# A change to a kernel

A Trainium2 kernel in raw Bass. Each change is traced through the code before it is run; then its result is given, and at the end why.

## The kernel

This version passes the check below. Parts that the changes do not touch are left out, as marked.

~~~python
from contextlib import ExitStack
import concourse.bass as bass
from concourse import mybir
F32 = mybir.dt.float32
F16 = mybir.dt.float16
I32 = mybir.dt.int32
ALU = mybir.AluOpType
ACT = mybir.ActivationFunctionType
AX_X = mybir.AxisListType.X
P = 128
NODES = 64
E = 8
HID = 512
CH = HID // P
LAYERS = 3
QUAD = 4
GT = 4
# ... lines 18 to 23 stand in the diff
PS = AS * WS
EPS = 1e-5
BIG = 3.0e38
def flat(ap):
    return ap.rearrange("p a b -> p (a b)")
def wait_from(eng, sem, value):
    if not isinstance(value, int) or value > 0:
        eng.wait_ge(sem, value)
def turns(eng, n, step):
    step(0)
    with eng.Fori(1, n) as i:
        step(i)
def program(nc, ins, out):
    TOK = ins["x"].shape[0] * NODES
    NT = TOK // P
# ... lines 39 to 60 stand in the diff
        ones = sb("ones", [P, P], F16)
        ones16 = sb("ones16", [1, P], F16)
        hold = sb("hold", [P, 1], F32)
        mhalf = sb("mhalf", [P, GT], F32)
# ... lines 65 to 70 stand in the diff
        gru_b = sb("gru_b", [P, 5], F32)
        b2rows = sb("b2rows", [1, 2, 2, E * P], F16)
        relbias = sb("relbias", [1, 2, 2 * P], F16)
        gate_b = sb("gate_b", [P, 2, E], F32)
        S = sb("S", [P, NT, E], F32)
        prob = sb("prob", [P, 2, NT], F32)
        pos = sb("pos", [P, 2, NT], I32)
# ... lines 78 to 81 left out
        banks = [ctx.enter_context(nc.psum_tensor(f"bank{i}", [P, 512], F32)) for i in range(8)]
        dma_sems = [ctx.enter_context(nc.semaphore(f"indexed{i}")) for i in range(8)]
        zeroed = ctx.enter_context(nc.semaphore("slots_zeroed"))
        phase(nc, setup, ins, locals())
        phase(nc, first_norm, locals())
# ... lines 87 to 97 stand in the diff
    had = list(nc.free_semaphores)
    run(nc, *args)
    used = sorted(had[:had.index(nc.free_semaphores[0])])
    if not used:
        return
    with nc.Block() as block:
        @block.gpsimd
        def _(pool):
            first = used[0]
            for a, b in zip(used, used[1:] + [None]):
                if b != a + 1:
                    pool.sem_clear(range(first, a + 1))
                    first = b
def setup(nc, ins, k):
    X, ADJ, MASK = k["X"], k["ADJ"], k["MASK"]
    banks, VT, NT, NBLK = k["banks"], k["VT"], k["NT"], k["NBLK"]
    ident, identf = k["ident"], k["identf"]
    with ExitStack() as ctx:
        def sb(name, shape, dt):
            return ctx.enter_context(nc.sbuf_tensor(name, shape, dt))
        def sem(name):
            return ctx.enter_context(nc.semaphore(name))
        V = sb("V", [P, P], F32)
        SM = sb("SM", [P, 15, P], F32)
        ST = sb("ST", [P, 12, P], F32)
        b2f = sb("b2f", [1, 2, E * P], F32)
# ... lines 124 to 142 stand in the diff
                sp.dma_start(dst, src).then_inc(loaded, 16)
                nsmall[0] += 16
            rows = lambda a: a.rearrange("e (c p) -> (e c) p", p=P)
            small(V[0:32, :], rows(ins["L0_ffn_b1"]))
# ... lines 147 to 163 left out
            small(gbf[:, 0, :], ins["L0_ffn_bg"].rearrange("(a e) -> a e", a=1).to_broadcast([P, E]))
            small(gbf[:, 1, :], ins["L1_ffn_br"].rearrange("(a e) -> a e", a=1).to_broadcast([P, E]))
            sp.dma_start(X[:, :, :], k["x_v"]).then_inc(x_loaded, 16)
            sp.wait_ge(x_loaded, 16)
# ... lines 168 to 174 stand in the diff
            pool.memset(k["ones"][:, :], 1.0)
# ... lines 176 to 181 stand in the diff
            pool.affine_select(out=k["before"][:, :], in_=k["before"][:, :], compare_op=ALU.is_ge, fill=1.0,
                               base=0, pattern=[[-1, P]], channel_multiplier=1).then_inc(consts, 1)
            for e in range(E):
                pool.memset(k["revidx"][:, e:e + 1], float(E - e)).then_inc(pchain, 1)
            pool.memset(MASK[:, :, :], 0.0).then_inc(mask_zero, 1)
# ... lines 187 to 196 stand in the diff
            pe.wait_ge(loaded, NSMALL)
            pe.wait_ge(vchain, 1)
            pe.transpose(banks[0][:, 0:k["NV"]], V[0:k["NV"], :], identf[0:k["NV"], 0:k["NV"]]).then_inc(small_ps, 1)
# ... lines 200 to 211 left out
        def _(dve):
            done = [0]
# ... lines 214 to 252 left out
            for h in range(2):
                part = slice(h * NODES, (h + 1) * NODES)
                dve.tensor_scalar(MASK[part, :, part], ADJ[part, :, :], 0, None, ALU.not_equal)
def tile_of(buf, t):
    return flat(buf[:, bass.ds(t, 1), :])
def tiles_of(buf, t, n):
    return buf[:, bass.ds(t, n), :]
def passes(pe, out, lhs, rhs, start, stop):
    pe.matmul(out, lhs(0), rhs(0), start=start, stop=False, skip_group_check=True)
    pe.matmul(out, lhs(0), rhs(1), start=False, stop=False, skip_group_check=True)
    return pe.matmul(out, lhs(1), rhs(0), start=False, stop=stop, skip_group_check=True)
# ... lines 264 to 289 left out
    def step(s, j):
        for d, do in stages:
            if not isinstance(s, int) or 0 <= s - d < n:
                do(s - d, (j - d) % ring)
# ... lines 294 to 301 left out
def first_norm(nc, k):
    X, ROWS, NG = k["X"], k["ROWS"], k["NG"]
    with ExitStack() as ctx:
        def sb(name, shape):
            return [ctx.enter_context(nc.sbuf_tensor(f"n_{name}{p}", shape, F32)) for p in range(2)]
        norm, st, mv, rstd = sb("norm", [P, GT, P]), sb("st", [P, GT, 6]), sb("mv", [P, GT, 2]), sb("rstd", [P, GT])
        lns = [ctx.enter_context(nc.semaphore("n_" + n)) for n in ("stats", "aggr", "var", "rstd", "norm")]
        hi, lo = (ctx.enter_context(nc.semaphore("n_" + n)) for n in ("hi", "lo"))
        block = ctx.enter_context(nc.Block())
        @block.vector
        def _(dve):
            def stats(g, p):
                part_norm(dve, k, lambda q: tile_of(X, GT * g + q), st[p], mv[p], lns, g + 1)
            def norms(g, p):
                wait_from(dve, hi, g - 1)
                finish_norm(dve, lambda q: tile_of(X, GT * g + q), lambda q: norm[p][:, q, :], mv[p], rstd[p], lns, g + 1)
            def los(g, p):
                dve.wait_ge(hi, g + 1)
                rows = tiles_of(ROWS, GT * g, GT)
                lo_part(dve, rows[:, :, P:2 * P], norm[p][:, :, :], rows[:, :, 0:P]).then_inc(lo, 1)
            staggered(dve, NG, 2, [(0, stats), (2, los), (1, norms)])
        @block.scalar
        def _(act):
            def his(g, p):
                act.wait_ge(lns[4], g + 1)
                act.activation(tiles_of(ROWS, GT * g, GT)[:, :, 0:P], norm[p][:, :, :], ACT.Copy, scale=AS).then_inc(hi, 1)
            staggered(act, NG, 2, [(0, his)])
        @block.gpsimd
        def _(pool):
            staggered(pool, NG, 2, [(0, lambda g, p: root(pool, k, mv[p], rstd[p], lns, g + 1))])
def gated_graph(nc, k):
    X, MASK, ROWS, WHH, WIH = k["X"], k["MASK"], k["ROWS"], k["WHH"], k["WIH"]
    ident, gru_b, banks = k["ident"], k["gru_b"], k["banks"]
    QUADS = k["NG"] // QUAD
    PER = LAYERS * QUAD
    with ExitStack() as ctx:
        def sb(name, shape, dt):
            return ctx.enter_context(nc.sbuf_tensor(name, shape, dt))
        def sem(name):
            return ctx.enter_context(nc.semaphore("a_" + name))
# ... lines 342 to 344 left out
        H = [sb(f"a_H{p}", [P, GW], F32) for p in four]
        two = range(2)
# ... lines 347 to 350 left out
        N = [sb(f"a_N{j}", [P, GW], F32) for j in two]
# ... lines 352 to 355 left out
        agg_ps, agg_hi, agg_lo, r_ps, z_ps, n_ps, r_sb, z_sb, y_sb = (
            sem(n) for n in ("agg_ps", "agg_hi", "agg_lo", "r_ps", "z_ps", "n_ps", "r_sb", "z_sb", "y_sb"))
        t1, t2, n_sb, u_sb, zh_sb, h_new, h_hi, h_lo = (
            sem(n) for n in ("t1", "t2", "n_sb", "u_sb", "zh_sb", "h_new", "h_hi", "h_lo"))
        tok_ps, tok_sb = sem("tok_ps"), sem("tok_sb")
# ... lines 361 to 364 left out
        def quads(eng, step):
            def quad(it):
                for s in range(PER):
                    step(PER * it + s, it, s // QUAD, s % QUAD)
            turns(eng, QUADS, quad)
        def has(m):
# ... lines 371 to 376 stand in the diff
                wait_from(pe, r_sb, n)
                passes(pe, BR[:, :], lambda s: WHH[:, s, 0:P], lambda s: hT[p][:, s, :], True, False)
                wait_from(pe, t1, n)
                passes(pe, BH[:, :], lambda s: WHH[:, s, 2 * P:], lambda s: hT[p][:, s, :], True, True)
                wait_from(pe, y_sb, n)
# ... lines 382 to 399 left out
            def turn_over(dst, p):
                for s in range(2):
                    for q in range(GT):
                        i = pe.transpose(dst[:, s, q * P:(q + 1) * P], hT[p][:, s, q * P:(q + 1) * P], ident[:, :])
                return i
# ... lines 405 to 468 left out
            def step(m, it, l, p):
                if l:
                    back(2 * QUAD * it + QUAD * (l - 1) + p + 1, p)
                else:
                    begin(QUAD * it + p, p)
                if has(m - 2):
                    new(m - 2, p % 2)
                act.wait_ge(agg_ps, m + 1)
                act.activation(agg[p % 2][:, 0, :], AG[p % 2][:, :], ACT.Copy).then_inc(agg_hi, 1)
                if has(m - 2):
                    hi(m - 2, (p - 2) % QUAD)
                if has(m - 1):
                    gates(m - 1, (p - 1) % 2)
# ... lines 482 to 515 left out
            def lo(n, p):
                dve.wait_ge(h_hi, n + 1)
                dve.tensor_tensor(hT[p][:, 1, :], H[p][:, :], hT[p][:, 0, :], ALU.subtract).then_inc(h_lo, 1)
            def step(m, it, l, p):
                if l == 0:
                    if has(m - PER):
                        end(QUAD * (it - 1) + p, p)
                    begin(QUAD * it + p, p)
                if has(m - 2):
                    state(m - 2, p % 2, (p - 2) % QUAD)
                dve.wait_ge(agg_hi, m + 1)
                dve.tensor_tensor(agg[p % 2][:, 1, :], AG[p % 2][:, :], agg[p % 2][:, 0, :], ALU.subtract)\
                    .then_inc(agg_lo, 1)
                if has(m - 2):
                    lo(m - 2, (p - 2) % QUAD)
                if has(m - 1):
                    inner(m - 1, (p - 1) % 2)
# ... lines 533 to 541 left out
        def _(pool):
            def step(m, it, l, p):
                if l == 0:
                    pool.wait_ge(start_H, QUAD * it + p + 1)
                pool.wait_ge(z_sb, m + 1)
                pool.tensor_tensor(Z[p % 2][:, :], Z[p % 2][:, :], H[p][:, :], ALU.mult).then_inc(zh_sb, 1)
            quads(pool, step)
def router(nc, k):
    X, ROWS, S, WGATE, NG, ident, banks = k["X"], k["ROWS"], k["S"], k["WGATE"], k["NG"], k["ident"], k["banks"]
    with ExitStack() as ctx:
        def sb(name, shape, dt=F32):
            return [ctx.enter_context(nc.sbuf_tensor(f"s_{name}{p}", shape, dt)) for p in range(2)]
        def sem(name):
            return ctx.enter_context(nc.semaphore("s_" + name))
        norm, st, mv, rstd = sb("norm", [P, GT, P]), sb("st", [P, GT, 6]), sb("mv", [P, GT, 2]), sb("rstd", [P, GT])
        xT = sb("xT", [P, 2, GW], F16)
        lns = [sem(n) for n in ("stats", "aggr", "var", "rstd", "norm")]
        hi, lo, t_ps, hi_T, lo_T, s_ps, score = (sem(n) for n in ("hi", "lo", "t_ps", "hi_T", "lo_T", "s_ps", "score"))
        TB, SC = banks[0:4], banks[4:6]
        block = ctx.enter_context(nc.Block())
        @block.vector
        def _(dve):
# ... lines 564 to 568 left out
            def los(g, p):
                dve.wait_ge(hi, g + 1)
                rows = tiles_of(ROWS, GT * g, GT)
# ... lines 572 to 578 left out
        def _(act):
            def his(g, p):
                act.wait_ge(lns[4], g + 1)
                act.activation(tiles_of(ROWS, GT * g, GT)[:, :, 0:P], norm[p][:, :, :], ACT.Copy, scale=AS).then_inc(hi, 1)
            def turned(g, p):
                act.wait_ge(t_ps, g + 1)
                wait_from(act, s_ps, g - 1)
                for s in range(2):
                    act.activation(xT[p][:, s, :], TB[2 * p + s][:, :], ACT.Copy).then_inc(hi_T, 1)
            staggered(act, NG, 2, [(2, turned), (0, his)])
# ... lines 589 to 608 left out
        def _(pool):
            staggered(pool, NG, 2, [(0, lambda g, p: root(pool, k, mv[p], rstd[p], lns, g + 1))])
def route(nc, k, tag):
    S, prob, pos, owner, revidx, banks = k["S"], k["prob"], k["pos"], k["owner"], k["revidx"], k["banks"]
    NT, NBLK = k["NT"], k["NBLK"]
    with ExitStack() as ctx:
        def sb(name, shape, dt):
            return ctx.enter_context(nc.sbuf_tensor("r" + tag + name, shape, dt))
        def sem(name):
            return ctx.enter_context(nc.semaphore("r" + tag + name))
        top = [sb(f"top{c}", [P, NT], F32) for c in range(2)]
        who = sb("who", [P, NT], F32)
# ... lines 621 to 627 left out
        full = sb("full", [P, E, 16 * 4], F32)
# ... lines 629 to 633 left out
        chain, picked, ranked, iota_done, weighed = (sem(n) for n in ("chain", "picked", "ranked", "iota", "weighed"))
        MAXB = NT * P // BLK
        block = ctx.enter_context(nc.Block())
        @block.gpsimd
# ... lines 638 to 643 stand in the diff
            def link(i):
                done[0] += 1
                i.then_inc(chain, 1)
                dve.wait_ge(chain, done[0])
# ... lines 648 to 700 left out
        def _(pe):
            pe.wait_ge(picked, 1)
            pe.matmul(banks[0][:, 0:NT * E], k["before"][:, :], flat(both[:, :, :]), start=True, stop=True)\
                .then_inc(ranked, 1)
            pe.matmul(banks[1][:, 0:NT * E], k["ones"][:, :], flat(both[:, :, :]), start=True, stop=True)\
                .then_inc(ranked, 1)
        @block.scalar
        def _(act):
# ... lines 709 to 728 stand in the diff
                sp.dma_start(w[:, :, :].rearrange("p s n -> p (s n)"), k["kept"][n]).then_inc(back, 16)
            sp.wait_ge(back, 32)
def scatter_weights(nc, ins, k, sent):
    W1, W2, VT, MASK, ADJ, banks, ident, NT = (k[n] for n in ("W1", "W2", "VT", "MASK", "ADJ", "banks", "ident", "NT"))
    with ExitStack() as ctx:
        def sb(name, shape, dt):
            return ctx.enter_context(nc.sbuf_tensor("w_" + name, shape, dt))
        def sem(name):
            return ctx.enter_context(nc.semaphore("w_" + name))
        N = E * HID
        stage = [sb(f"stage{m}", [P, N], F32) for m in range(2)]
        SPL = sb("SPL", [P, 2, N], F16)
        G = SPL[:, :, :].rearrange("p s n -> p (s n)").bitcast(F32)
        H = N // 2
        OUT = sb("OUT", [P, 2, H], F16)
        few = OUT[:, :, :].rearrange("p s n -> p (s n)")[:, 0:NT * NODES]
# ... lines 745 to 762 stand in the diff
                         ins["L0_ffn_W1"].rearrange("e (c p) d -> p (e c) d", p=P)).then_inc(loaded[0], 16)
            sp.dma_start(stage[1][:, :].rearrange("p (e h) -> p e h", e=E),
                         ins["L0_ffn_W2"].rearrange("e d h -> d e h")).then_inc(loaded[1], 16)
            sp.wait_ge(lo, 1)
            sp.dma_start(stage[0][:, :].rearrange("p (e h) -> p e h", e=E),
                         ins["L1_ffn_W1"].rearrange("e d h -> d e h")).then_inc(loaded[0], 16)
            sp.wait_ge(lo, 2)
            sp.dma_start(stage[1][:, :].rearrange("p (n d) -> p n d", d=P),
                         ins["L1_ffn_W2"].rearrange("e (c p) d -> p (e c) d", p=P)).then_inc(loaded[1], 16)
            for c in range(4):
                sp.wait_ge(lo2, c + 1)
                sp.dma_start(k["kept"][c // 2].rearrange("p (s n) -> p s n", s=2)[:, :, c % 2 * H:(c % 2 + 1) * H],
                             OUT[:, :, :]).then_inc(stored, 16)
# ... lines 776 to 782 stand in the diff
                    act.wait_ge(t_ps, 16)
                act.activation(SPL[:, 0, :], stage[m][:, :], ACT.Copy, scale=WS).then_inc(hi, 1)
                for b in range(16 * m, 16 * m + 16):
                    act.wait_ge(t_ps, b + 1)
                    act.activation(W[:, b // 8 % 2, (b % 8) * 512:(b % 8 + 1) * 512],
                                   banks[4 + b % 4][:, 0:256].bitcast(F16), ACT.Copy).then_inc(t_sb, 1)
# ... lines 789 to 797 left out
        def _(pe):
            for b in range(32):
                if b % 8 == 0:
                    pe.wait_ge(lo, 1 + b // 16)
# ... lines 802 to 809 left out
            for n in range(E * CH):
                i = pe.matmul(banks[0][:, n:n + 1], stage[0][:, n * P:(n + 1) * P],
                              VT[:, k["C_LNB"] + n // CH:k["C_LNB"] + n // CH + 1], start=True, stop=True)
# ... lines 813 to 823 stand in the diff
                    lambda: dve.tensor_tensor(few, few, few, ALU.mult),
                    lambda: dve.tensor_scalar(few, few, 400.0, None, ALU.is_lt))):
                step().then_inc(chain, 1)
                dve.wait_ge(chain, n + 1)
            dve.tensor_reduce(cnt[:, :], few, AX_X, ALU.add).then_inc(counted, 1)
            for m in range(2):
                dve.wait_ge(hi, m + 1)
                part(SPL[:, 1, :], stage[m][:, :], SPL[:, 0, :]).then_inc(lo, 1)
# ... lines 832 to 840 left out
            for c in range(4):
                dve.wait_ge(hi2, c + 1)
                part(OUT[:, 1, :], half_of(c), OUT[:, 0, :]).then_inc(lo2, 1)
            dve.wait_ge(b_ps, 1)
            dve.tensor_tensor(VT[:, k["C_B1B"]:k["C_B1B"] + E * CH], VT[:, k["C_B1B"]:k["C_B1B"] + E * CH],
# ... lines 846 to 899 stand in the diff
                pe.wait_ge(x_loaded[j], 16 * (i + 1))
# ... lines 901 to 926 stand in the diff
                return pe.value_load(owner[0:1, bass.ds(b, 1)], min_val=0, max_val=E - 1)
            turn_over(0, 0, 0)
            up(0, 0, who(0))
# ... lines 930 to 938 stand in the diff
        def _(act):
            def step(b, j, i):
                e = act.value_load(owner[0:1, bass.ds(b, 1)], min_val=0, max_val=E - 1)
                wait_from(act, y_ps, b - RING + 1)
                def hidden(c):
                    act.wait_ge(h_ps, 4 * b + c + 1)
                    wait_from(act, h_lo, 4 * b + c - 3)
                    act.activation(hf[c][:, :], HB[c][:, :], func, bias=VT[:, bass.ds(e * CH + b1_col + c, 1)],
# ... lines 947 to 953 stand in the diff
                    hi(c - 1)
                hi(CH - 1)
            rounds(act, step)
        @block.vector
        def _(dve):
# ... lines 959 to 968 stand in the diff
                if c == 2:
                    turned(1, 1)
                lo(0, 0, c)
# ... lines 972 to 995 stand in the diff
    with ExitStack() as ctx:
        def sb(name, shape, dt):
            return ctx.enter_context(nc.sbuf_tensor("c_" + name, shape, dt))
# ... lines 999 to 1005 stand in the diff
        sg = [sb(f"sg{p}", [P, GT, P], F32) for p in two]
        norm_c, rl = [sb("norm_c", [P, GT, P], F32)] * 2, [sb("rl", [P, GT, P], F32)] * 2
        tok_b, vs = [sb("tok_b", [P, 2, GT, P], F16)] * 2, [sb("vs", [P, 2, GT, P], F16)] * 2
# ... lines 1009 to 1018 left out
        VG = SIG
        VS = sb("VS", [P, 2, 2, P], F16)
# ... lines 1021 to 1027 stand in the diff
            sem(n) for n in ("hi_a", "lo_a", "a_ps", "a_sb", "v_ps", "sg_sb", "val_sb", "v_hi", "v_lo",
                             "rel_ps", "rel_sb", "x_rel"))
        hi_b, lo_b, b_ps, b_sb, score_ps, score, hi_c, lo_c = (
            sem(n) for n in ("hi_b", "lo_b", "b_ps", "b_sb", "score_ps", "score", "hi_c", "lo_c"))
        (rv_set, rows_packed, g_zero, g_clip, g_ps, g_at, g_hg_ps, g_hg, g_bias, g_sum, g_sig, g_val, g_hi, g_ops,
         g_used) = (sem("g_" + n) for n in ("rv", "packed", "zero", "clip", "ps", "at", "hgps", "hg", "bias", "sum",
# ... lines 1034 to 1036 left out
        TAh, TBh = halves(TA), halves(TBk)
# ... lines 1038 to 1040 left out
        def if_general(eng):
            n = eng.value_load(k["general"][0:1, 0:1], min_val=0, max_val=NT * P * NODES)
            return eng.If(n > 0)
        block = ctx.enter_context(nc.Block())
        @block.gpsimd
        def _(pool):
# ... lines 1047 to 1083 stand in the diff
                for s in range(2):
                    for q in range(GT):
                        i = pe.transpose(dst[:, s, q * P:(q + 1) * P], src[:, s, q, :], ident[:, :])
                return i
            def turn_a(g, p):
                pe.wait_ge(lo_a, g + 1)
                turn_over(TAh, tok_a[p]).then_inc(a_ps, 1)
# ... lines 1091 to 1148 left out
        def _(act):
# ... lines 1150 to 1181 left out
            def turned_b(g, p):
                act.wait_ge(b_ps, g + 1)
                wait_from(act, score_ps, g)
                act.activation(flat(xT_b[p][:, :, :]), flat(TBh), ACT.Copy).then_inc(b_sb, 1)
# ... lines 1186 to 1188 left out
                    .then_inc(hi_c, 1)
            staggered(act, NG, 2, [(2, relu), (1, sig), (0, his_a), (1, v_his), (0, turned_a), (1, general),
                                   (2, his_b), (2, turned_b), (2, his_c)])
# ... lines 1192 to 1198 stand in the diff
                for v in two:
                    dve.wait_ge(sg_sb, 2 * g + v + 1)
                    dve.scalar_tensor_tensor(out=val[p][:, 2 * v:2 * v + 2, :], in0=Vv[v][:, :, 0, :], scalar=1 / AS,
# ... lines 1202 to 1205 left out
            def sums(g, p):
                xg = flat(tiles_of(X, GT * g, GT))
                dve.wait_ge(rel_sb, g + 1)
                dve.tensor_tensor(xg, xg, flat(rl[p][:, :, :]), ALU.add).then_inc(x_rel, 1)
# ... lines 1210 to 1219 left out
            def general(g, p):
                with if_general(dve):
# ... lines 1222 to 1224 left out
                    for h in two:
                        part = slice(h * NODES, (h + 1) * NODES)
# ... lines 1227 to 1268 left out
            def los_c(g, p):
                dve.wait_ge(hi_c, g + 1)
                rows = tiles_of(ROWS, GT * g, GT)
                lo_part(dve, rows[:, :, P:2 * P], norm_c[p][:, :, :], rows[:, :, 0:P]).then_inc(lo_c, 1)
            def scores(g, p):
                dve.wait_ge(score_ps, g + 1)
                dve.tensor_tensor(tiles_of(S, GT * g, GT), SC[:, 0:GT * E].rearrange("p (q e) -> p q e", e=E),
                                  k["gate_b"][:, 1:2, :].to_broadcast([P, GT, E]), ALU.add).then_inc(score, 1)
            staggered(dve, NG, 2, [(0, mixture), (1, values), (0, norms_a), (2, sums), (0, los_a), (1, v_los),
                                   (1, general), (2, norms_b), (3, los_c), (2, los_b), (2, norms_c), (3, scores)])
def combine(nc, k):
    NG, X = k["NG"], k["X"]
    RG = 4
# ... lines 1282 to 1314 stand in the diff
    import concourse.bacc as _bacc
    from concourse import mybir as _mybir
# ... lines 1317 to 1325 left out
    shape = inputs["x"].shape
# ... lines 1327 to 1330 left out
~~~

## The check

Each version is built for the chip and then run in the instruction-level simulator with its race detector on. The run must end, and the outputs must be finite and agree with the reference within bounds. A version can fail by a data race, a semaphore race, a deadlock, NaN or inf, wrong values, a read of memory that it has not written, or a refusal by the build. The simulator fills memory that was never written with NaN and refuses most reads of bytes that still belong to an earlier tile.

## Change 1, to the kernel above

~~~diff
--- before.py
+++ after.py
@@ -18,6 +18,8 @@
 GW = GT * P
 BLK = 512
 RING = 3
+XRING = 6
+ROW = 2 * P + 4
 RELS = 39
 AS = 16.0
 WS = 64.0
@@ -39,22 +41,22 @@
     NG = NT // GT
     NBLK = 2 * TOK // BLK + E - 1
     NBLK += -NBLK % RING
-    NZERO = NBLK * BLK // (2 * P)
     x_v = ins["x"].rearrange("(t g) n d -> (g n) t d", g=2)
     out_v = out.rearrange("(t g) n d -> (g n) t d", g=2)
     adj_v = ins["adj"].rearrange("(t g) s n -> (g s) t n", g=2)
     with ExitStack() as ctx:
         def sb(name, shape, dt, c=ctx):
             return c.enter_context(nc.sbuf_tensor(name, shape, dt))
-        slots = nc.dram_tensor("slots", [NBLK * BLK, 2 * P], F16).ap()
+        slots = [nc.dram_tensor(f"slots{m}", [NBLK * BLK, ROW], F16).ap() for m in range(2)]
         kept = [nc.dram_tensor(f"kept{m}", [P, 2 * E * HID], F16).ap() for m in range(2)]
-        results = nc.dram_tensor("results", [NBLK * BLK, P], F32).ap()
+        results = [nc.dram_tensor(f"results{m}", [2 * TOK + BLK, P], F32).ap() for m in range(2)]
         X = sb("X", [P, NT, P], F32)
         ADJ = sb("ADJ", [P, NT, NODES], I32)
         MASK = sb("MASK", [P, NT, P], F16)
         W1 = sb("W1", [P, 2, E * HID], F16)
         W2 = sb("W2", [P, 2, E * CH * P], F16)
-        ROWS = sb("ROWS", [P, NT, 2 * P], F16)
+        EMPTY = W1[:, 0, 0:GT * ROW].rearrange("p (r c) -> p r c", r=GT)
+        ROWS = sb("ROWS", [P, NT, ROW], F16)
         ident = sb("ident", [P, P], F16)
         identf = sb("identf", [P, P], F32)
         before = sb("before", [P, P], F16)
@@ -65,6 +67,7 @@
         revidx = sb("revidx", [P, E], F32)
         WHH = sb("WHH", [P, 2, 3 * P], F16)
         WIH = sb("WIH", [P, LAYERS, 2, 3 * P], F16)
+        dest = WIH[:, 1, 0, 0:2 * NT].bitcast(I32)
         WREL = sb("WREL", [P, 3, 2, 2 * P], F16)
         WGATE = sb("WGATE", [P, 2, 2, E], F16)
         VT = sb("VT", [P, 96], F32)
@@ -87,11 +90,11 @@
         phase(nc, gated_graph, locals())
         phase(nc, router, locals())
         phase(nc, route, locals(), "1")
-        phase(nc, scatter_weights, ins, locals(), dma_sems[0])
+        phase(nc, scatter_weights, ins, locals(), dma_sems[0:2])
         phase(nc, experts, locals(), "1", ACT.Relu, C_B1A, 0)
         phase(nc, relational, ins, locals())
         phase(nc, route, locals(), "2")
-        phase(nc, scatter_reload, locals(), dma_sems[1])
+        phase(nc, scatter_reload, locals(), dma_sems[2:4])
         phase(nc, experts, locals(), "2", ACT.Gelu, C_B1B, 1)
         combine(nc, locals())
 def phase(nc, run, *args):
@@ -124,19 +127,17 @@
         rbf = sb("rbf", [1, 2 * P], F32)
         wr = sb("wr", [P, E], F32)
         gbf = sb("gbf", [P, 2, E], F32)
-        zero = k["W1"][:, 0, 0:4 * P]
         prod = sb("prod", [P, 6, 3 * P], F32)
         loaded = sem("small_loaded")
         x_loaded = sem("x_loaded")
         adj_loaded = sem("adj_loaded")
-        zeroed = k["zeroed"]
         consts = sem("consts")
         pchain, vchain = sem("pool_chain"), sem("dve_chain")
         small_ps, small_sb = sem("small_ps"), sem("small_sb")
         mask_zero = sem("mask_zero")
         nsmall = [0]
         block = ctx.enter_context(nc.Block())
-        slots = k["slots"]
+        EMPTY = k["EMPTY"]
         @block.sync
         def _(sp):
             def small(dst, src):
@@ -168,7 +169,7 @@
         NSMALL = nsmall[0]
         @block.gpsimd
         def _(pool):
-            pool.memset(zero, 0.0).then_inc(pchain, 1)
+            pool.memset(EMPTY[:, :, :], 0.0).then_inc(pchain, 1)
             pool.memset(ident[:, :], 0.0).then_inc(pchain, 1)
             pool.memset(identf[:, :], 0.0).then_inc(pchain, 1)
             pool.memset(k["before"][:, :], 0.0).then_inc(pchain, 1)
@@ -176,6 +177,8 @@
             pool.memset(k["mhalf"][:, :], -0.5)
             pool.memset(k["ones16"][:, :], AS).then_inc(consts, 1)
             pool.wait_ge(pchain, 4)
+            pool.iota(EMPTY[:, :, 2 * P:2 * P + 2].bitcast(I32), pattern=[[1, GT], [1, 1]], base=2 * NT * P,
+                      channel_multiplier=GT)
             for m in (ident, identf):
                 pool.affine_select(out=m[:, :], in_=m[:, :], compare_op=ALU.not_equal, fill=1.0, base=0,
                                    pattern=[[-1, P]], channel_multiplier=1).then_inc(consts, 1)
@@ -187,10 +190,6 @@
         @block.scalar
         def _(act):
             act.dma_start(ADJ[:, :, :], k["adj_v"]).then_inc(adj_loaded, 16)
-            act.wait_ge(pchain, 1)
-            zrows = slots.rearrange("(n p r) c -> n p (r c)", p=P, r=2)
-            for n in range(zrows.shape[0]):
-                act.dma_start(zrows[n], zero).then_inc(zeroed, 16)
         @block.tensor
         def _(pe):
             pe.wait_ge(consts, 4)
@@ -371,6 +370,12 @@
             return not isinstance(m, int) or m >= 0
         LAST = PER * QUADS
         block = ctx.enter_context(nc.Block())
+        @block.sync
+        def _(sp):
+            for slots in k["slots"]:
+                rows = slots.rearrange("(n p r) c -> n p (r c)", p=P, r=GT)
+                for n in range(k["NBLK"]):
+                    sp.dma_start(rows[n], flat(k["EMPTY"][:, :, :])).then_inc(k["zeroed"], 16)
         @block.tensor
         def _(pe):
             def h_parts(n, p):
@@ -638,6 +643,7 @@
         def _(pool):
             pool.iota(steps[:, :], pattern=[[1, 2 * NBLK]], base=0, channel_multiplier=0,
                       allow_small_or_imprecise_dtypes=True).then_inc(iota_done, 1)
+            pool.iota(k["dest"], pattern=[[P, NT]], base=0, channel_multiplier=1)
         @block.vector
         def _(dve):
             done = [0]
@@ -709,20 +715,42 @@
             act.wait_ge(picked, 2)
             act.activation(prob[:, 0, :], gap[:, :], ACT.Sigmoid, scale=1 / PS)
             act.activation(prob[:, 1, :], gap[:, :], ACT.Sigmoid, scale=-1 / PS)
-def send_rows(pool, k, sent):
-    for t in range(k["NT"]):
-        for c in range(2):
-            pool.indirect_dma_start(
-                out=k["slots"], out_offset=bass.IndirectOffsetOnAxis(ap=k["pos"][:, c, t:t + 1], axis=0),
-                in_=k["ROWS"][:, t, :], in_offset=None).then_inc(sent, 16)
-    pool.wait_ge(sent, 32 * k["NT"])
+def label_rows(dve, k, c, h, labelled):
+    NT = k["NT"]
+    part = slice(h * NT // 2, (h + 1) * NT // 2)
+    ids = k["ROWS"][:, part, 2 * P:2 * P + 2].bitcast(I32)
+    shares = k["ROWS"][:, part, 2 * P + 2:2 * P + 4].bitcast(F32)
+    one = lambda a: a.rearrange("p (t o) -> p t o", o=1)
+    dve.tensor_scalar(ids, one(k["dest"][:, part]), c * NT * P, None, ALU.add)
+    dve.tensor_copy(shares, one(k["prob"][:, c, part])).then_inc(labelled, 1)
+def label_all(dve, k, labelled, sent):
+    for h in range(2):
+        label_rows(dve, k, 0, h, labelled)
+    for h in range(2):
+        dve.wait_ge(sent[h], 16 * (k["NT"] // 2))
+        label_rows(dve, k, 1, h, labelled)
+def send_rows(pool, k, slots, labelled, sent):
+    H = k["NT"] // 2
+    for c in range(2):
+        for h in range(2):
+            pool.wait_ge(labelled, 2 * c + h + 1)
+            for t in range(h * H, (h + 1) * H):
+                pool.indirect_dma_start(
+                    out=slots, out_offset=bass.IndirectOffsetOnAxis(ap=k["pos"][:, c, t:t + 1], axis=0),
+                    in_=k["ROWS"][:, t, :], in_offset=None).then_inc(sent[h], 16)
+    for h in range(2):
+        pool.wait_ge(sent[h], 32 * H)
 def scatter_reload(nc, k, sent):
     with ExitStack() as ctx:
         back = ctx.enter_context(nc.semaphore("weights_back"))
+        labelled = ctx.enter_context(nc.semaphore("labelled2"))
         block = ctx.enter_context(nc.Block())
         @block.gpsimd
         def _(pool):
-            send_rows(pool, k, sent)
+            send_rows(pool, k, k["slots"][1], labelled, sent)
+        @block.vector
+        def _(dve):
+            label_all(dve, k, labelled, sent)
         @block.sync
         def _(sp):
             for n, w in enumerate((k["W1"], k["W2"])):
@@ -745,18 +773,18 @@
         def half_of(c):
             return (G, stage[1][:, :])[c // 2][:, c % 2 * H:(c % 2 + 1) * H]
         cnt = sb("cnt", [P, 1], F32)
-        onesf = sb("ones", [P, P], F32)
+        onesf = k["WIH"][:, 0, 0, 0:2 * P].bitcast(F32)
         loaded = [sem(f"loaded{m}") for m in range(2)]
-        stored = sem("stored")
+        stored, labelled = sem("stored"), sem("labelled")
         (hi, lo, t_ps, t_sb, gained, hi2, lo2, b_ps, b_new, chain, ones_set, counted, total) = (
             sem(n) for n in ("hi", "lo", "t_ps", "t_sb", "gained", "hi2", "lo2", "b_ps", "b_new", "chain",
                              "ones_set", "counted", "total"))
         block = ctx.enter_context(nc.Block())
         @block.gpsimd
         def _(pool):
-            pool.memset(onesf[:, :], 1.0).then_inc(ones_set, 1)
-            pool.wait_ge(k["zeroed"], k["NZERO"] * 16)
-            send_rows(pool, k, sent)
+            pool.memset(onesf, 1.0).then_inc(ones_set, 1)
+            pool.wait_ge(k["zeroed"], 2 * k["NBLK"] * 16)
+            send_rows(pool, k, k["slots"][0], labelled, sent)
         @block.sync
         def _(sp):
             sp.dma_start(stage[0][:, :].rearrange("p (n d) -> p n d", d=P),
@@ -776,7 +804,6 @@
             sp.wait_ge(stored, 64)
         @block.scalar
         def _(act):
-            act.wait_ge(k["zeroed"], k["NZERO"] * 16)
             for m, W in enumerate((W1, W2)):
                 act.wait_ge(loaded[m], 16)
                 if m:
@@ -813,11 +840,13 @@
             i.then_inc(b_ps, 1)
             pe.wait_ge(ones_set, 1)
             pe.wait_ge(counted, 1)
-            pe.matmul(banks[1][:, 0:1], onesf[:, :], cnt[:, :], start=True, stop=True).then_inc(total, 1)
+            pe.matmul(banks[1][:, 0:1], onesf, cnt[:, :], start=True, stop=True).then_inc(total, 1)
         @block.vector
         def _(dve):
             def part(out, src, first):
                 return dve.scalar_tensor_tensor(out=out, in0=src, scalar=WS, in1=first, op0=ALU.mult, op1=ALU.subtract)
+            for h in range(2):
+                label_rows(dve, k, 0, h, labelled)
             for n, step in enumerate((
                     lambda: dve.tensor_scalar(few, flat(ADJ[:, :, :]), 1, RELS + 2, ALU.max, ALU.min),
                     lambda: dve.tensor_scalar(few, few, 21.0, None, ALU.subtract),
@@ -846,54 +875,68 @@
                               banks[0][:, 0:E * CH], ALU.add).then_inc(b_new, 1)
             dve.wait_ge(total, 1)
             dve.tensor_copy(k["general"][:, :], banks[1][:, 0:1])
+            for h in range(2):
+                dve.wait_ge(sent[h], 16 * (NT // 2))
+                label_rows(dve, k, 1, h, labelled)
 def experts(nc, k, tag, func, b1_col, m):
     W1, W2, VT, b2rows, owner, banks, ident = (k[n] for n in ("W1", "W2", "VT", "b2rows", "owner", "banks", "ident"))
     NBLK = k["NBLK"]
-    x_rows = k["slots"].rearrange("(b p r) c -> p b (r c)", p=P, r=BLK // P)
-    y_rows = k["results"].rearrange("(b p r) c -> p b (r c)", p=P, r=BLK // P)
+    x_rows = k["slots"][m].rearrange("(b p r) c -> p b (r c)", p=P, r=BLK // P)
     with ExitStack() as ctx:
         def sb(name, shape, dt):
             return ctx.enter_context(nc.sbuf_tensor("e" + tag + name, shape, dt))
         def sem(name):
             return ctx.enter_context(nc.semaphore("e" + tag + name))
         ring = range(RING)
-        xs = [sb(f"xs{j}", [P, GT, 2, P], F16) for j in ring]
+        six = range(XRING)
+        xs = [k["ROWS"][:, GT * j:GT * (j + 1), :] for j in six]
         xT = [sb(f"xT{j}", [P, 2, BLK], F16) for j in ring]
         hf = [sb(f"hf{c}", [P, BLK], F32) for c in range(CH)]
         hs = [sb(f"hs{j}", [P, 2, CH, BLK], F16) for j in ring]
         ys = [sb(f"ys{j}", [P, BLK], F32) for j in ring]
-        x_loaded = [sem(f"x_loaded{j}") for j in ring]
+        x_loaded = [sem(f"x_loaded{j}") for j in six]
         y_stored = [sem(f"y_stored{j}") for j in ring]
         xT_ps, xT_sb, h_ps, h_f32, h_hi, h_lo, y_ps, y_sb = (
             sem(n) for n in ("xT_ps", "xT_sb", "h_ps", "h_f32", "h_hi", "h_lo", "y_ps", "y_sb"))
         HB, TB, YB = banks[0:4], banks[4], banks[5:8]
         TBh = TB[:, :].bitcast(F16).rearrange("p (s n) -> p s n", s=2)
         def rounds(eng, step):
-            for j in ring:
+            whole = NBLK // XRING - 1
+            for j in six:
                 step(j, j, 0)
-            with eng.Fori(1, NBLK // RING - 1) as i:
-                for j in ring:
-                    step(RING * i + j, j, i)
-            for j in ring:
-                step(NBLK - RING + j, j, NBLK // RING - 1)
+            with eng.Fori(1, whole) as i:
+                for j in six:
+                    step(XRING * i + j, j, i)
+            for b in range(whole * XRING, NBLK):
+                step(b, b % XRING, b // XRING)
+        def uses(j, i):
+            return XRING // RING * i + j // RING
         last = lambda b: isinstance(b, int) and b == NBLK - 1
         block = ctx.enter_context(nc.Block())
         @block.sync
         def _(sp):
             def load(b, j):
-                sp.dma_start(xs[j][:, :, :, :].rearrange("p r s d -> p (r s d)"),
+                sp.dma_start(xs[j][:, :, :].rearrange("p r c -> p (r c)"),
                              flat(x_rows[:, bass.ds(b, 1), :])).then_inc(x_loaded[j], 16)
-            for j in ring:
+            for j in six:
                 load(j, j)
             def step(b, j, i):
-                if not (isinstance(b, int) and b + RING >= NBLK):
-                    sp.wait_ge(xT_ps, b + 1)
-                    load(b + RING, j)
-                sp.wait_ge(y_sb, b + 1)
-                sp.dma_start(flat(y_rows[:, bass.ds(b, 1), :]), ys[j][:, :]).then_inc(y_stored[j], 16)
+                if not (isinstance(b, int) and b + XRING >= NBLK):
+                    sp.wait_ge(y_stored[j % RING], 16 * GT * (uses(j, i) + 1))
+                    load(b + XRING, j)
             rounds(sp, step)
+        @block.gpsimd
+        def _(pool):
+            def step(b, j, i):
+                pool.wait_ge(y_sb, b + 1)
+                for q in range(GT):
+                    pool.indirect_dma_start(
+                        out=k["results"][m],
+                        out_offset=bass.IndirectOffsetOnAxis(ap=xs[j][:, q, 2 * P:2 * P + 2].bitcast(I32), axis=0),
+                        in_=ys[j % RING][:, q * P:(q + 1) * P], in_offset=None).then_inc(y_stored[j % RING], 16)
+            rounds(pool, step)
             for j in ring:
-                sp.wait_ge(y_stored[j], 16 * (NBLK // RING))
+                pool.wait_ge(y_stored[j], 16 * GT * (NBLK // RING))
         @block.tensor
         def _(pe):
             def turn_over(b, j, i):
@@ -901,26 +944,26 @@
                 wait_from(pe, xT_sb, b)
                 for s in range(2):
                     for q in range(GT):
-                        t = pe.transpose(TBh[:, s, q * P:(q + 1) * P], xs[j][:, q, s, :], ident[:, :])
+                        t = pe.transpose(TBh[:, s, q * P:(q + 1) * P], xs[j][:, q, s * P:(s + 1) * P], ident[:, :])
                 t.then_inc(xT_ps, 1)
             def up(b, j, e):
                 pe.wait_ge(xT_sb, b + 1)
                 for c in range(CH):
                     wait_from(pe, h_f32, 4 * b + c - 3)
                     passes(pe, HB[c][:, :], lambda s: W1[:, s, bass.ds(e * HID + c * P, P)],
-                           lambda s: xT[j][:, s, :], True, True).then_inc(h_ps, 1)
+                           lambda s: xT[j % RING][:, s, :], True, True).then_inc(h_ps, 1)
             def down(b, j, e):
                 wait_from(pe, y_sb, b - RING + 1)
                 for q in range(GT):
-                    o = YB[j][:, q * P:(q + 1) * P]
+                    o = YB[j % RING][:, q * P:(q + 1) * P]
                     for s in range(2):
                         pe.matmul(o, k["ones16"][:, :], b2rows[:, m, s, bass.ds(e * P, P)],
                                   start=(q == 0 and s == 0), stop=False, skip_group_check=True)
                 pe.wait_ge(h_lo, 4 * b + 4)
                 for q in range(GT):
-                    o = YB[j][:, q * P:(q + 1) * P]
+                    o = YB[j % RING][:, q * P:(q + 1) * P]
                     for c in range(CH):
-                        t = passes(pe, o, lambda s: hs[j][:, s, c, q * P:(q + 1) * P],
+                        t = passes(pe, o, lambda s: hs[j % RING][:, s, c, q * P:(q + 1) * P],
                                    lambda s: W2[:, s, bass.ds(e * HID + c * P, P)], False, c == CH - 1)
                 t.then_inc(y_ps, 1)
             def who(b):
@@ -930,9 +973,9 @@
             turn_over(1, 1, 0)
             def step(b, j, i):
                 if not last(b):
-                    up(b + 1, (j + 1) % RING, who(b + 1))
+                    up(b + 1, (j + 1) % XRING, who(b + 1))
                 if not (isinstance(b, int) and b >= NBLK - 2):
-                    turn_over(b + 2, (j + 2) % RING, i + (j + 2) // RING)
+                    turn_over(b + 2, (j + 2) % XRING, i + (j + 2) // XRING)
                 down(b, j, who(b))
             rounds(pe, step)
         @block.scalar
@@ -947,7 +990,7 @@
                                    scale=1 / PS).then_inc(h_f32, 1)
                 def hi(c):
                     act.wait_ge(h_f32, 4 * b + c + 1)
-                    act.activation(hs[j][:, 0, c, :], hf[c][:, :], ACT.Copy, scale=AS).then_inc(h_hi, 1)
+                    act.activation(hs[j % RING][:, 0, c, :], hf[c][:, :], ACT.Copy, scale=AS).then_inc(h_hi, 1)
                 hidden(0)
                 for c in range(1, CH):
                     hidden(c)
@@ -959,10 +1002,10 @@
             def turned(b, j):
                 dve.wait_ge(xT_ps, b + 1)
                 wait_from(dve, h_ps, 4 * (b - RING + 1))
-                dve.tensor_copy(flat(xT[j][:, :, :]), flat(TBh)).then_inc(xT_sb, 1)
+                dve.tensor_copy(flat(xT[j % RING][:, :, :]), flat(TBh)).then_inc(xT_sb, 1)
             def lo(b, j, c):
                 dve.wait_ge(h_hi, 4 * b + c + 1)
-                dve.scalar_tensor_tensor(out=hs[j][:, 1, c, :], in0=hf[c][:, :], scalar=AS, in1=hs[j][:, 0, c, :],
+                dve.scalar_tensor_tensor(out=hs[j % RING][:, 1, c, :], in0=hf[c][:, :], scalar=AS, in1=hs[j % RING][:, 0, c, :],
                                          op0=ALU.mult, op1=ALU.subtract).then_inc(h_lo, 1)
             turned(0, 0)
             for c in range(CH):
@@ -972,24 +1015,25 @@
             def step(b, j, i):
                 for c in range(CH):
                     if c == 2 and not (isinstance(b, int) and b >= NBLK - 2):
-                        turned(b + 2, (j + 2) % RING)
+                        turned(b + 2, (j + 2) % XRING)
                     if not last(b):
-                        lo(b + 1, (j + 1) % RING, c)
+                        lo(b + 1, (j + 1) % XRING, c)
                 dve.wait_ge(y_ps, b + 1)
-                wait_from(dve, y_stored[j], i * 16)
-                dve.tensor_scalar(ys[j][:, :], YB[j][:, :], 1 / PS, None, ALU.mult).then_inc(y_sb, 1)
+                wait_from(dve, y_stored[j % RING], 16 * GT * uses(j, i))
+                for q in range(GT):
+                    t = dve.tensor_scalar(ys[j % RING][:, q * P:(q + 1) * P], YB[j % RING][:, q * P:(q + 1) * P],
+                                          xs[j][:, q, 2 * P + 2:2 * P + 4].bitcast(F32), 1 / PS, ALU.mult, ALU.mult)
+                t.then_inc(y_sb, 1)
             rounds(dve, step)
 def mix(dve, k, G, t0, sem_half, sem_full, n):
+    xg = flat(tiles_of(k["X"], t0, GT))
     for c, done in ((0, sem_half), (1, sem_full)):
-        for q in range(GT):
-            x = tile_of(k["X"], t0 + q)
-            i = dve.scalar_tensor_tensor(out=x, in0=G[c][:, q, :], scalar=k["prob"][:, c, bass.ds(t0 + q, 1)], in1=x,
-                                         op0=ALU.mult, op1=ALU.add)
-        i.then_inc(done, 1)
+        dve.tensor_tensor(xg, xg, flat(G[:, c, :, :]), ALU.add).then_inc(done, 1)
         dve.wait_ge(done, n)
-def gather(pool, k, t, c, dst, sem):
-    pool.indirect_dma_start(out=dst, out_offset=None, in_=k["results"],
-                            in_offset=bass.IndirectOffsetOnAxis(ap=k["pos"][:, c, t:t + 1], axis=0)).then_inc(sem, 16)
+def fetch(sp, k, m, g, G, sem):
+    rows = k["results"][m][0:2 * k["NT"] * P, :].rearrange("(c t p) d -> p c t d", c=2, p=P)
+    for c in range(2):
+        sp.dma_start(G[:, c, :, :], rows[:, c, bass.ds(GT * g, GT), :]).then_inc(sem, 16)
 def relational(nc, ins, k):
     X, MASK, ADJ, ROWS, WREL, WGATE, S = (k[n] for n in ("X", "MASK", "ADJ", "ROWS", "WREL", "WGATE", "S"))
     ident, banks, NG, NT = k["ident"], k["banks"], k["NG"], k["NT"]
@@ -999,7 +1043,7 @@
         def sem(name):
             return ctx.enter_context(nc.semaphore("c_" + name))
         two = range(2)
-        G = [[sb(f"G{p}{c}", [P, GT, P], F32) for c in two] for p in two]
+        G = [sb(f"G{p}", [P, 2, GT, P], F32) for p in two]
         norm_a, norm_b = ([sb(f"norm_{n}{p}", [P, GT, P], F32) for p in two] for n in "ab")
         tok_a = [sb(f"tok_a{p}", [P, 2, GT, P], F16) for p in two]
         xT_a = [sb(f"xT_a{p}", [P, 2, GW], F16) for p in two]
@@ -1021,7 +1065,7 @@
         HOT = sb("HOT", [P, 2, P], F16)
         RV = sb("RV", [P, RELS], F32)
         relrows = nc.dram_tensor("relrows", [RELS, 4 * P], F32).ap()
-        gathered = k["dma_sems"][2:4]
+        gathered = [sem(f"fetched{p}") for p in two]
         half, full = sem("half"), sem("full")
         ln_a, ln_b, ln_c = ([sem(n + a) for n in ("stats", "aggr", "var", "rstd", "norm")] for a in "abc")
         hi_a, lo_a, a_ps, a_sb, v_ps, sg_sb, val_sb, v_hi, v_lo, rel_ps, rel_sb, x_rel = (
@@ -1047,37 +1091,29 @@
             for r in range(RELS):
                 i = pool.memset(RV[:, r:r + 1], float(r + 2))
             i.then_inc(rv_set, 1)
-            def fetch(g, tiles):
-                if g < NG:
-                    if g >= 2:
-                        pool.wait_ge(full, g - 1)
-                    for q in tiles:
-                        for c in two:
-                            gather(pool, k, GT * g + q, c, G[g % 2][c][:, q, :], gathered[g % 2])
-            fetch(0, range(GT))
-            fetch(1, range(GT))
             for s in range(NG + 2):
                 if s < NG:
                     root(pool, k, mv[0][s % 2], rstd[0][s % 2], ln_a, s + 1)
                 if s >= 2:
                     root(pool, k, mv[1][s % 2], rstd[1][s % 2], ln_b, s - 1)
-                fetch(s + 2, range(2))
-                if s >= 2:
                     root(pool, k, mv[2][s % 2], rstd[2][s % 2], ln_c, s - 1)
-                fetch(s + 2, range(2, GT))
         @block.sync
         def _(sp):
             for n, name in enumerate(("b_fwd", "bg_fwd", "b_bwd", "bg_bwd")):
                 sp.dma_start(relrows[:, n * P:(n + 1) * P], ins["L1_gnn_" + name]).then_inc(rows_packed, 16)
+            for g in two:
+                fetch(sp, k, 0, g, G[g], gathered[g])
             sp.wait_ge(rows_packed, 64)
-            with if_general(sp):
-                def group(g):
+            for g in range(NG):
+                with if_general(sp):
                     def rel(r):
                         wait_from(sp, g_used, (g * RELS + r) * GT)
                         sp.dma_start(BB[:, :, :, :].rearrange("p a b c -> p (a b c)"),
                                      relrows[bass.ds(r, 1), :].to_broadcast([P, 4 * P])).then_inc(g_bias, 16)
                     turns(sp, RELS, rel)
-                turns(sp, NG, group)
+                if g + 2 < NG:
+                    sp.wait_ge(full, g + 1)
+                    fetch(sp, k, 0, g + 2, G[g % 2], gathered[g % 2])
         @block.tensor
         def _(pe):
             def turn_over(dst, src):
@@ -1192,7 +1228,7 @@
         @block.vector
         def _(dve):
             def mixture(g, p):
-                dve.wait_ge(gathered[p], 64 * (g - p) + 128)
+                dve.wait_ge(gathered[p], 16 * (g - p) + 32)
                 mix(dve, k, G[p], GT * g, half, full, g + 1)
                 part_norm(dve, k, xs_of(g), st[0][p], mv[0][p], ln_a, g + 1)
             def values(g, p):
@@ -1282,33 +1318,31 @@
     with ExitStack() as ctx:
         def sem(name):
             return ctx.enter_context(nc.semaphore("d_" + name))
-        G = [[ctx.enter_context(nc.sbuf_tensor(f"d_G{p}{c}", [P, GT, P], F32)) for c in range(2)] for p in range(RG)]
-        gathered = k["dma_sems"][4:4 + RG]
+        G = [ctx.enter_context(nc.sbuf_tensor(f"d_G{p}", [P, 2, GT, P], F32)) for p in range(RG)]
+        fetched = [sem(f"fetched{p}") for p in range(RG)]
         half, full, stored = sem("half"), sem("full"), sem("stored")
         block = ctx.enter_context(nc.Block())
-        @block.gpsimd
-        def _(pool):
+        @block.sync
+        def _(sp):
             for g in range(NG):
                 if g >= RG:
-                    pool.wait_ge(full, g - RG + 1)
-                for q in range(GT):
-                    for c in range(2):
-                        gather(pool, k, GT * g + q, c, G[g % RG][c][:, q, :], gathered[g % RG])
+                    sp.wait_ge(full, g - RG + 1)
+                fetch(sp, k, 1, g, G[g % RG], fetched[g % RG])
         @block.vector
         def _(dve):
             def four(it):
                 for p in range(RG):
                     g = RG * it + p
-                    dve.wait_ge(gathered[p], 16 * 2 * GT * (it + 1))
+                    dve.wait_ge(fetched[p], 32 * (it + 1))
                     mix(dve, k, G[p], GT * g, half, full, g + 1)
             turns(dve, NG // RG, four)
-        @block.sync
-        def _(sp):
+        @block.scalar
+        def _(act):
             def group(g):
-                sp.wait_ge(full, g + 1)
-                sp.dma_start(k["out_v"][:, bass.ds(GT * g, GT), :], tiles_of(X, GT * g, GT)).then_inc(stored, 16)
-            turns(sp, NG, group)
-            sp.wait_ge(stored, 16 * NG)
+                act.wait_ge(full, g + 1)
+                act.dma_start(k["out_v"][:, bass.ds(GT * g, GT), :], tiles_of(X, GT * g, GT)).then_inc(stored, 16)
+            turns(act, NG, group)
+            act.wait_ge(stored, 16 * NG)
 _UNUSED = ("nodemask",)
 def kernel(**inputs):
     import numpy as _np
~~~

### Trace

1. Hunks in order.
- Constants `XRING = 6`, `ROW = 260`.
- `slots` and `results` become two DRAM tensors each. `results` has `2*TOK + BLK` rows. `ROWS` widens to 260 columns. `EMPTY` aliases W1 columns 0..1039, `dest` aliases WIH layer 1.
- `setup`: memset and iota of `EMPTY`; the ACT zeroing DMAs go.
- `gated_graph`: a new sync queue copies `EMPTY` to both `slots`, counted by `zeroed`.
- `route`: iota of `dest`.
- `label_rows`, `label_all`, `send_rows`: semaphores `labelled`, `sent[h]`.
- `scatter_weights`: `onesf` aliases WIH layer 0; the ACT wait on `zeroed` goes; labels are added.
- `experts`: xs live in ROWS, ring 6, indirect scatter on Pool, share multiply on DVE.
- `mix`, `fetch`, `relational`, `combine`: plain loads replace the gathers.

2. `EMPTY`. `pool.memset(EMPTY)` increments `pchain`; `pool.wait_ge(pchain, 4)` precedes the iota, so the order is closed. Columns 256:258 as I32 give [P, 4, 1] with value 2·NT·128 + 4p + r, at most 2·TOK + 511, inside `2*TOK + BLK` rows. Column 258:260 stays zero, so empty slots carry share 0. The iota has no increment, but its reader is in a later Block, as with the unincremented `ones` memset.

3. Zeroing. `slots` has NBLK·512 rows; `(n p r)` with p=128, r=4 gives exactly NBLK pieces. Two tensors give 2·NBLK·16 increments, and Pool waits for `2 * k["NBLK"] * 16`. All rows of both tensors are initialised before the first scatter.

4. Removed ACT wait. Does ACT overwrite W1 while zeroing DMAs still read `EMPTY`? ACT's first W1 write comes after `act.wait_ge(loaded[m], 16)`, then SPL, lo, t_ps. `loaded[0]` comes from `sp.dma_start(stage[0]...)`, issued on the same sync queue after all the `EMPTY` copies. "DMA: Bandwidth & Descriptors" in the Trainium skill says that within one queue of one engine, when a later descriptor completes an earlier one has finished reading, though not writing. Both transfers have 128 partitions outermost, so k = 16 on the same engines, and the full 16 covers every engine. `EMPTY` is only read, so this covers the WAR. The writes into `slots` are covered by Pool's own wait. The cover is thin: a detector that does not credit queue order would report it.

5. Aliases in WIH. WIH is last read in `gated_graph`; `dest` is written in `route`, `onesf` in `scatter_weights`. Layer 1 and layer 0 are disjoint. `dest` needs 2·NT ≤ 384. `onesf` is 256 F16 = 128 F32 columns. `dest` = 128t + p, rewritten in route 2 with the same values.

6. Labels. With H = NT/2: DVE labels c=0, h=0 and 1, so `labelled` = 2. Pool sends half 0 after 1 and half 1 after 2. DVE waits `sent[h]` ≥ 16·H; increments for c=1 cannot occur before `labelled` reaches 3+h, so only c=0 sends meet that wait. Final wait 32·H matches two passes. In `scatter_weights` the c=1 labels come last on DVE; nothing DVE waits on earlier needs Pool beyond `ones_set`, which Pool sets first. No cycle. Ids fit fp32 exactly. Byte offsets 520t+512 and 520t+516 are multiples of 4.

7. Experts ring. Block b = 6i + j uses ys/xT/hs slot j%3; since 6 is a multiple of 3 this equals b%3. `uses` = 2i + j//3 = b//3. b=0: DVE waits 0. b=3: waits 64, block 0's four scatters. b=9 (i=1, j=3): uses 3, waits 192, blocks 0, 3, 6. Exact. Sync reloads slot j at b+6 after `y_stored[j % RING]` ≥ 64·(b//3+1), so offsets, shares and transposes of b are all done. The next increment of that semaphore needs DVE to have passed the same value.

8. `rounds`. `whole = NBLK//6 - 1`; prologue 0..5, loop up to 6·whole−1, tail 6·whole..NBLK−1, six or nine trips as NBLK is a multiple of 3. In a nine-trip tail, b = NBLK−9 still loads b+6 = NBLK−3, correctly guarded. `x_loaded[j]` ≥ 16(i+1) with i = b//6 fits; turn_over(b+2) passes i + (j+2)//6. Last Pool wait 64·NBLK/3 is each slot's total.

9. DVE scale: PSUM input, fp32 [P,1] pointer scalar and immediate 1/PS, SBUF output. Legal: one PSUM tensor input. Pool touches only SBUF and DRAM. The xs bytes reach DVE and Pool through x_loaded → PE → xT_ps/y_ps → y_sb.

10. Scatter into `results`. Real ids are unique. Do empty slots collide? Within one DMA, q is fixed and rows 4p+q are distinct. Blocks b and b+1 that are both empty name the same pad rows, and Pool does not wait for b's completion before issuing b+1; only b+3 is held. The hardware gives no write order there. The bytes are zeros and never read (`fetch` takes `[0:2*NT*P]`), so values cannot suffer. It is an unordered write pair on one Pool queue. `send_rows` already issues many unordered scatters into one tensor, which shows that a same-queue indirect scatter need not be reported, but those rows were distinct, so this does not settle it.

11. Do ROWS contents survive? `send_rows` ends with its waits before `experts` overwrites ROWS; `relational` rewrites them before route 2. ROWS needs NT ≥ 24 for six slots; the shape lines are left out. ROWS grows by 8·NT bytes while separate xs buffers and `ones` vanish.

12. `fetch` layout `(c t p)` matches id c·NT·128 + 128t + p. Relational wait: g=0: 32; g=2: 64; g=3: 16·2+32 = 64. Two DMAs of 16 each fit. Refill waits `full` g+1, set by `mixture(g)`. Could the interleaved general branch hold it up? Sync finishes general(g) using `g_used` from group g, run at DVE step g+1, before mixture(g+2) at step g+2; no cycle. NG separate `value_load`s on sync are static; register use is not visible.

13. `mix` adds G to X with waits on half and full each time. In `combine`, `fetched[p]` ≥ 32(it+1), refill waits `full` g−3, and stores move to ACT with a final wait 16·NG. Correct.

14. Weighing: counts, layout and values all close. The riskiest places are the `EMPTY` read against ACT's W1 write, closed by `act.wait_ge(loaded[m], 16)` on the same queue, and the pad-row writes, harmless in value but unordered in the strict sense. Should it fail, a data race reported at one of these is the likeliest form; the forecast is a pass with that reserve.

Verdict before the run: it passes the check (chance of passing: 60 in 100).

### Result

The version produced NaN or inf.

~~~text
NonfiniteError: ROWS has 6 nan elements, 0.018028846153846156%
~~~

## Trying a fix

The message counts 6 NaN elements in `ROWS`; 6 is 0.018028846% of 33280 = 128 × 260, one `k["ROWS"][:, t, :]` source of `send_rows`. `label_rows` puts an I32 id and an F32 share into columns 256 to 259 of these F16 rows. A copy typed F16 takes each 16-bit half as a number, and the low half of a valid share can have an all-ones F16 exponent and nonzero fraction. The wider `ROWS` row with `shares` bitcast to F32 set this off. The copies can carry 32-bit words. F32 suits them: shares stay finite, small ids are subnormal, and two finite F16 halves never form an F32 NaN. The `EMPTY` copies and the `experts` loads carry the same mixed rows and need the same type.

~~~diff
--- before.py
+++ after.py
@@ -48,5 +48,5 @@
         def sb(name, shape, dt, c=ctx):
             return c.enter_context(nc.sbuf_tensor(name, shape, dt))
-        slots = [nc.dram_tensor(f"slots{m}", [NBLK * BLK, ROW], F16).ap() for m in range(2)]
+        slots = [nc.dram_tensor(f"slots{m}", [NBLK * BLK, ROW // 2], F32).ap() for m in range(2)]
         kept = [nc.dram_tensor(f"kept{m}", [P, 2 * E * HID], F16).ap() for m in range(2)]
         results = [nc.dram_tensor(f"results{m}", [2 * TOK + BLK, P], F32).ap() for m in range(2)]
@@ -376,5 +376,5 @@
                 rows = slots.rearrange("(n p r) c -> n p (r c)", p=P, r=GT)
                 for n in range(k["NBLK"]):
-                    sp.dma_start(rows[n], flat(k["EMPTY"][:, :, :])).then_inc(k["zeroed"], 16)
+                    sp.dma_start(rows[n], flat(k["EMPTY"][:, :, :]).bitcast(F32)).then_inc(k["zeroed"], 16)
         @block.tensor
         def _(pe):
@@ -738,5 +738,5 @@
                 pool.indirect_dma_start(
                     out=slots, out_offset=bass.IndirectOffsetOnAxis(ap=k["pos"][:, c, t:t + 1], axis=0),
-                    in_=k["ROWS"][:, t, :], in_offset=None).then_inc(sent[h], 16)
+                    in_=k["ROWS"][:, t, :].bitcast(F32), in_offset=None).then_inc(sent[h], 16)
     for h in range(2):
         pool.wait_ge(sent[h], 32 * H)
@@ -917,5 +917,5 @@
         def _(sp):
             def load(b, j):
-                sp.dma_start(xs[j][:, :, :].rearrange("p r c -> p (r c)"),
+                sp.dma_start(xs[j][:, :, :].rearrange("p r c -> p (r c)").bitcast(F32),
                              flat(x_rows[:, bass.ds(b, 1), :])).then_inc(x_loaded[j], 16)
             for j in six:
~~~

Every copy of a labelled row now has F32 on both sides: 130 words per row, 520 per partition for four rows, with the same bytes and counts. No cast arises, and the finite test stays on for the shares. The new risk is a refused bitcast, small since sliced tensors are bitcast elsewhere. The larger risk is a hidden one: the pad rows that several blocks in flight write in `results`. A pass is more likely than not. Chance of passing: 66 in 100.

The patched version failed with a data race.

~~~text
RaceCondition: Single-core race (core 0)
WRITE(results0) without proper synchronization with prior op WRITE(results0) that updates e1y_stored2 to 720, but this WRITE only waited on e1y_stored2 >= 704. Both are SDMA packets (numbered per (queue, engine) ring, over the whole run, in the order their producers registered them): prior is packet #268 on SWDGE queue 0 (qPoolDynamic) engine 0; current is packet #272 on SWDGE queue 0 (qPoolDynamic) engine 0: same ring (engine 0), but no packet from #268 up to (not including) #272 carries DMB or WB, and a bit on the later packet itself orders nothing before it. Remedy: DMB or WB on the earlier [cut]
[cut]
~~~

### A second try, on top of the first

The first fault is gone: the F32 copies ran, and another fault that it hid now shows, a race of two writes to `results0`; the message is cut. The prior write raises `e1y_stored2` from 704 to 720. As 704 = 64 × 11, it is the q = 0 scatter of block 35. The current one knows only 704. At one packet per scatter, #272 is four scatters after #268, thus q = 0 of block 36. `EMPTY` gives empty slots of all blocks the ids `2*TOK` + 4p + r, and one ring does not order two writes. `pool.wait_ge(y_sb, b + 1)` reaches only block b − 3's scatters. Within a block these ids differ, so it is enough that Pool waits for block b − 1's four scatters; this serves both `experts` phases and leaves layouts alone.

~~~diff
--- before.py
+++ after.py
@@ -930,4 +930,5 @@
             def step(b, j, i):
                 pool.wait_ge(y_sb, b + 1)
+                wait_from(pool, y_stored[(j + 2) % RING], 16 * GT * uses(j + 2, i))
                 for q in range(GT):
                     pool.indirect_dma_start(
~~~

Block b − 1 uses slot (j + 2) % 3, and `uses(j + 2, i)` counts that slot's blocks through b − 1. Block 0 gives 0 and is skipped, block 1 waits for 64, block 36 for 768 on slot 2. Pool itself issued every counted scatter, so no cycle arises, and later increments follow its wait. The remaining risk is a further fault in `relational` or `combine`, which may not have run yet. Chance of passing: 80 in 100.

The patched version passed the check.

The pass confirms the two patches together: F32 copies end the NaN report, and the Pool wait cures the write race for the check; neither was run on a chip. The F32 copies move the same bytes as the F16 copies did, so that patch only quiets the check. The wait orders more than needed, since real rows are distinct across blocks, and gives up overlap between scatters of neighbouring blocks. Giving the blocks in flight distinct pad ids in `EMPTY` would be another place to mend; no run tested the `experts` copy alone.

## Why change 1 failed

The check tests a copy's source for NaN in the dtype of the view through which the copy reads it, here F16, since `in_=k["ROWS"][:, t, :]` had no bitcast; before the change `ROWS` held only F16 numbers. On a chip equal dtypes, float32r apart, mean no cast: the Trainium skill's DMA page makes a plain copy the default. The second rule: one ring does not order a write after an earlier write. Before, `y_rows[:, bass.ds(b, 1), :]` gave each block rows of its own; pad ids are shared between blocks.

On a chip. Only the checker objects to this; by the code and the pages no harm to the result on a chip follows (not run).

The trace in hindsight. Step 6 went wrong. It tested the ids for fp32 exactness and both fields for 4-byte alignment, then left them, without asking in which dtype the bits written through `.bitcast(I32)` and `.bitcast(F32)` are read next. The next access, `in_=k["ROWS"][:, t, :]`, has no bitcast. Setting that line beside `shares`, with arbitrary low fraction bits over 128 partitions and NT tiles, makes an F16 NaN pattern practically certain. Steps 2 and 3 passed the similar F16 copy of `EMPTY` without looking at its dtype. Step 14's "counts, layout and values all close" therefore misses the dtype.

Step 10's observation stands: padding slots in different blocks name the same pad rows, with nothing ordering the writes. The first run stopped earlier; the run of the first try reached it and reported the race. Step 10 left open whether it would be reported.

To carry over. When a change packs integers or fp32 values into spare columns of a float16 buffer, check the dtype of every later DMA over those columns: this simulator reports NaN patterns in the dtype of the view through which the copy reads, even where only bytes move. When padding slots share destination rows, check also that the scatters which name them are ordered: it reports the race even where the rows are never read.
